# A change to a kernel

A Trainium2 kernel in raw Bass. Each change is traced through the code before it is run; then its result is given, and at the end why.

## The inputs

From the reference program:

~~~python
kernel_name = 'mk_perceiver_d1_seqx_r4_7ed362'
~~~

The reference program's inputs, by name, type and shape:

~~~text
x: float32 [1, 256, 512]
ctx_2048: float32 [1, 4096, 512]
mask_BxSx4224_bf0: bool [1, 256, 1056]
L0_xattn_wq: float32 [512, 512]
L0_xattn_wk: float32 [512, 512]
L0_xattn_wv: float32 [512, 512]
L0_xattn_wo: float32 [512, 512]
L0_attn_Wqa: float32 [512, 192]
L0_attn_g_qa: float32 [192]
L0_attn_Wqb: float32 [192, 3072]
L0_attn_Wkva: float32 [512, 192]
L0_attn_g_kva: float32 [128]
L0_attn_Wkvb: float32 [128, 4096]
L0_attn_Wo: float32 [2048, 512]
L0_ffn_router_w: float32 [512, 32]
L0_ffn_router_bias: float32 [32]
L0_ffn_w_gate: float32 [32, 512, 256]
L0_ffn_w_up: float32 [32, 512, 256]
L0_ffn_w_down: float32 [32, 256, 512]
L0_ffn_sw_gate: float32 [512, 512]
L0_ffn_sw_up: float32 [512, 512]
L0_ffn_sw_down: float32 [512, 512]
~~~

## The kernel

This version passes the check below. Parts that the changes do not touch are left out, as marked.

~~~python
from contextlib import ExitStack
import numpy as np
import concourse.bass as bass
from concourse import mybir
F32 = mybir.dt.float32
F32R = mybir.dt.float32r
ALU = mybir.AluOpType
ACT = mybir.ActivationFunctionType
AX = mybir.AxisListType.X
P = 128
T = 256
D = 512
NC = D // P
CTX = 4096
NG = CTX // 512
KEYS = CTX + T
HEADS, NOPE, ROPE, VDIM = 16, 128, 64, 128
Q_RANK, KV_RANK = 192, 128
QB = Q_RANK - P
PAIRS = HEADS // 2
E, GROUPS, TOP_GROUPS, TOP, I = 32, 8, 4, 8, 256
# ... lines 22 to 26 left out
XSCALE = 1.0 / float(np.sqrt(D))
MSCALE = float(NOPE + ROPE) ** -0.5
MASKED = -1e30
TAKEN = -3e38
T_WQ, T_WK, T_CT, T_WV, T_CN, T_WO, T_QKV, T_M = 0, 1, 2, 10, 11, 19, 20, 21
T_E = T_M + PAIRS
OFF = (0, 1280, 2304)
SLOT = 3072
X_SIZES = (1024, 1024)
Q_SIZES = (768, 768)
M_SIZES = (896, 1024)
# ... lines 38 to 52 stand in the diff
V_H = V_LN3 + 4
class Tile:
    def __init__(self, j, s):
        self.slot = s % 2
        self.loaded = (j + (s // 2 + 1)) * 16
        self.number = j * 2 + s
    def split(self, k):
        return self.number + 1 if k < 2 else self.number + (1 - T_E)
    def free(self, k):
        return self.number - 1 if k < 2 else self.number + (-1 - T_E)
def perceiver_layer(nc, x, small, wq, wk, wv, wo, ctx_t, ctx_n, w_qkv, w_rope, w_mla, w_exp, out):
    with ExitStack() as ctx:
        def sb(name, shape, dt=F32):
            return ctx.enter_context(nc.sbuf_tensor(name, shape, dt))
        def sem(name):
            return ctx.enter_context(nc.semaphore(name))
        bank = [ctx.enter_context(nc.psum_tensor(f"bank{b}", [P, 512], F32)) for b in range(8)]
        raw = sb("raw", [P, 2, SLOT])
        w_hi = sb("w_hi", [P, 2, SLOT], F32R)
        w_lo = sb("w_lo", [P, 2, SLOT], F32R)
        smalls = sb("smalls", [P, C_END])
        first_rows = sb("first_rows", [P, 2 * (D + P)])
        res = first_rows[:, :].rearrange("p (h n) -> p h n", h=2)[:, :, 0:D]
        ident = first_rows[:, D:D + P]
        zero_r = sb("zero_r", [P, P], F32R)
        xn = sb("xn", [P, 2, D])
# ... lines 79 to 104 stand in the diff
        def op(at, *shape):
            v = operands[:, at:at + int(np.prod(shape))]
            names = "abc"[:len(shape)]
            if len(shape) == 1:
                return v
# ... lines 110 to 118 stand in the diff
        kvc_hi, kvc_lo = ckr_hi[:, 0, :], ckr_lo[:, 0, :]
        kr_hi, kr_lo = ckr_hi[:, 1, :], ckr_lo[:, 1, :]
        mqk_hi, mqk_lo = op(4608, 2, 2, T), op(5632, 2, 2, T)
        mq_hi, mq_lo = mqk_hi[:, :, 0, :], mqk_lo[:, :, 0, :]
        mk_hi, mk_lo = mqk_hi[:, :, 1, :], mqk_lo[:, :, 1, :]
        mv_hi, mv_lo = op(7168, 2, 2, T), op(8192, 2, 2, T)
        mpt_hi, mpt_lo = op(9216, 2, 512), op(10240, 2, 512)
# ... lines 126 to 132 stand in the diff
        qkv_row = row(2176, 768).rearrange("p (h n) -> p h n", h=2)
        qc_row = row(640, 512).rearrange("p (h n) -> p h n", h=2)
        kvc_row = row(1408, 256).rearrange("p (h n) -> p h n", h=2)
# ... lines 136 to 158 left out
        used = [sem(f"used{k}") for k in range(3)]
        bank_full = [sem(f"bank_full{b}") for b in range(8)]
        ev_hi = sem("ev_hi")
        ev_lo = sem("ev_lo")
# ... lines 163 to 166 left out
        power_set = sem("power_set")
        var_ready = sem("var_ready")
        rstd_ready = sem("rstd_ready")
# ... lines 170 to 178 stand in the diff
        last_rope = sem("last_rope")
        rows_ready = sem("rows_ready")
        m_bias_ready = sem("m_bias_ready")
# ... lines 182 to 200 left out
        def split_hi(act, t, k, sizes, first=False):
            act.wait_ge((loaded_b if k else loaded_a)[t.slot], t.loaded)
            if not first:
                act.wait_ge(used[k], t.free(k))
            at, n = OFF[k], sizes[k]
            act.copy(w_hi[:, t.slot, at:at + n], raw[:, t.slot, at:at + n]).then_inc(hi_split[k], 1)
        def split_lo(eng, t, k, sizes):
            eng.wait_ge(hi_split[k], t.split(k))
            at, n = OFF[k], sizes[k]
            eng.tensor_tensor(w_lo[:, t.slot, at:at + n], raw[:, t.slot, at:at + n],
                              w_hi[:, t.slot, at:at + n].bitcast(F32), ALU.subtract) \
               .then_inc(lo_split[k], 1)
# ... lines 213 to 226 left out
        def out_hi(act, b, full, hi, n, rows=slice(0, P), at=0, scale=1.0):
            act.wait_ge(bank_full[b], full)
            act.activation(hi, bank[b][rows, at:at + n], ACT.Copy, scale=scale).then_inc(ev_hi, 1)
        def out_lo(dve, b, number, hi, lo, n, rows=slice(0, P), at=0):
            dve.wait_ge(ev_hi, number)
            dve.tensor_tensor(lo, bank[b][rows, at:at + n], hi.bitcast(F32), ALU.subtract) \
               .then_inc(ev_lo, 1)
        def flat(v):
            return v.rearrange("p a b -> p (a b)")
        def half(h):
            return slice(h * P, h * P + P)
        def chunks(v, b, h, rows, at, n):
            return v[rows, at:at + n, half(h)], bank[b][rows, 0:n * P].rearrange("p (c n) -> p c n", c=n)
        def half_hi(act, b, full, hi, h, n, rows=slice(0, P), at=0):
# ... lines 241 to 243 left out
        def half_lo(dve, b, number, hi, lo, h, n, rows=slice(0, P), at=0):
# ... lines 245 to 248 left out
        def tokens_hi(act, b, full, hi, h):
            for k in range(2):
                half_hi(act, b + k, full, hi, h, 2, at=2 * k)
        def tokens_lo(dve, b, number, hi, lo, h):
            for k in range(2):
                half_lo(dve, b + k, number + k, hi, lo, h, 2, at=2 * k)
# ... lines 255 to 266 left out
        def rope_keys(eng, h):
# ... lines 268 to 270 left out
            eng.tensor_tensor(kr_cos[h], raw_k, cos, ALU.mult).then_inc(kr_part, 1)
# ... lines 272 to 276 left out
            both = [P, 2, ROPE]
            eng.tensor_tensor(kr_row[:, h, :].rearrange("p (d n) -> p d n", d=2),
                              kr_cos[h].unsqueeze(1).broadcast_to(both), kr_sin[h].unsqueeze(1).broadcast_to(both),
                              ALU.add).then_inc(kr_done, 1)
        block = ctx.enter_context(nc.Block())
        @block.sync
        def _(sp):
            def load(t, src, sizes, first=False):
                for part, k, at, n in ((loaded_a, 0, 0, sizes[0]), (loaded_b, 1, sizes[0], sum(sizes[1:]))):
                    if not first:
                        sp.wait_ge(lo_split[k], t.free(k))
                    sp.dma_start(raw[:, t.slot, OFF[k]:OFF[k] + n], src[:, at:at + n]).then_inc(part[t.slot], 16)
# ... lines 289 to 296 left out
            sp.dma_start(rope_raw, w_rope[:, :, :]).then_inc(rope_w_loaded, 16)
# ... lines 298 to 314 left out
            for k, (h, at, n) in enumerate(((0, 0, 512), (1, 0, 256), (1, 256, 256))):
                sp.wait_ge(res_done, 4 + 2 * NE - 1 + k)
                sp.dma_start(out[:, h, at:at + n], res[:, h, at:at + n]).then_inc(stored, 16)
            sp.wait_ge(stored, 48)
        @block.tensor
        def _(pe):
            def product(o, a, b, start, stop, told=None):
                ins = pe.matmul(o, a[0], b[0], start=start, stop=False)
                if told is not None:
# ... lines 324 to 331 stand in the diff
                pe.wait_ge(lo_split[k], t.split(k))
            def wcols(t, at, n, rows=P):
                return w_hi[0:rows, t.slot, at:at + n], w_lo[0:rows, t.slot, at:at + n]
            def x_chunk(t, c, at=0, n=512):
                return wcols(t, OFF[c // 2] + (c % 2) * 512 + at, n)
            def transpose_half(src, h, b, ready_sem, count, told=None):
                pe.wait_ge(ready_sem, count)
                for c in range(NC):
                    ins = pe.transpose(bank[b + c // 2][:, (c % 2) * P:(c % 2) * P + P],
                                       src[:, h, c * P:c * P + P], ident)
                    if told is not None and c == 0:
                        ins.then_inc(told, 1)
                    if c % 2:
                        ins.then_inc(bank_full[b + c // 2], 1)
            def project_t(t, first_bank, told=None, split=None):
                for m in range(NC):
                    b = first_bank + m // 2
                    for c in range(NC):
                        if m == 0 and c % 2 == 0:
                            ready(t, c // 2)
                            if split is not None:
                                pe.wait_ge(ev_lo, split + c // 2)
                        ins = product(bank[b][:, (m % 2) * T:(m % 2) * T + T], x_chunk(t, c, m * P, P),
                                      (xt_hi[:, c, :], xt_lo[:, c, :]), c == 0, c == NC - 1,
                                      told if m == c == 0 else None)
                        if m == NC - 1 and c == 1:
# ... lines 358 to 379 stand in the diff
            def project_q():
                for c in range(NC):
                    if c % 2:
                        ready(Tile(0, T_WQ), c // 2)
                    else:
                        pe.wait_ge(wq_lo_split, c // 2 + 1)
                        pe.wait_ge(ev_lo, V_LN1 + 2 + c // 2)
                    for m in range(NC):
# ... lines 388 to 390 left out
                        if c == 1 and m == NC - 1:
                            ins.then_inc(used[0], 1)
# ... lines 393 to 400 left out
            for h in range(2):
                transpose_half(xn, h, 4 * h, xn_ready, h + 1)
                for _ in range(2 + 2 * h):
                    zeros(7, True)
            project_q()
            project_t(Tile(0, T_WK), 4, told=used[1])
# ... lines 407 to 423 stand in the diff
            score_group(0, 1)
# ... lines 425 to 482 stand in the diff
                pe.wait_ge(qc_ready, 2 * (h + 1))
                for c in range(2):
                    ins = pe.transpose(bank[4 + 3 * h][:, c * P:c * P + P], qc_row[:, h, c * P:c * P + P], ident)
                ins.then_inc(bank_full[4 + 3 * h], 1)
            def transpose_kv(h):
                pe.wait_ge(rows_ready, h + 1)
                pe.transpose(bank[5 + h][:, 0:P], kvc_row[:, h, :], ident)
                ins = pe.transpose(bank[5 + h][:, P:2 * P], kr_row[:, h, :], ident)
                ins.then_inc(bank_full[5 + h], 1)
            def qkv_half(h, midway):
                t = Tile(0, T_QKV)
                for c in range(NC):
                    if c % 2 == 0:
                        pe.wait_ge(ev_lo, V_LN2 + 2 * h + c // 2)
# ... lines 497 to 500 left out
                    if h == 1 and c == 1:
                        ins.then_inc(used[0], 1)
# ... lines 503 to 521 left out
            pe.wait_ge(ev_lo, V_C)
# ... lines 523 to 526 left out
            pe.wait_ge(ev_lo, V_C + 1)
# ... lines 528 to 547 left out
            def rope_scores(told=None):
                for h, at, n in ((1, 0, T), (0, T, P)):
                    for a, b in ((qr_hi, kr_hi), (qr_hi, kr_lo), (qr_lo, kr_hi)):
                        for hd in range(2):
                            rows = slice(hd * ROPE, hd * ROPE + ROPE)
                            ins = pe.matmul(bank[2 + hd][:, at:at + n], a[rows, h, :], b[rows, 0:n],
                                            start=h == 1 and a is qr_hi and b is kr_hi, stop=False,
                                            skip_group_check=True)
# ... lines 556 to 590 left out
            def pair_step(j, s, first_out=False):
# ... lines 592 to 613 left out
                normed, rope = j * 8 + 4 * s, j * 2 + (s + 2)
# ... lines 615 to 649 left out
            last = Tile(0, T_M + PAIRS - 1)
            ring = (PAIRS - 1) % 2
            def score_last():
# ... lines 653 to 661 left out
                for d in range(2):
                    for a, b in ((qr_hi, kr_hi), (qr_hi, kr_lo), (qr_lo, kr_hi)):
                        for hd in range(2):
                            h = hd ^ d
                            rows = slice(hd * ROPE, hd * ROPE + ROPE)
# ... lines 667 to 784 left out
            pe.wait_ge(ev_lo, V_H + 1)
# ... lines 786 to 799 left out
            def down_last():
                s = NE - 1
                t = Tile(0, T_E + s)
                pe.wait_ge(ev_lo, V_H + s)
                ready(t, 1)
                for h, b, at, n in ((0, 6, 0, 512), (1, 7, 0, 256), (1, 0, 256, 256)):
                    if b > 5:
                        pe.wait_ge(res_done, 2 * s + h + 1)
# ... lines 808 to 814 left out
        def _(act):
# ... lines 816 to 827 left out
            for b in range(2):
                out_hi(act, 4 + b, F45["k"], flat(k_hi[:, 2 * b:2 * b + 2, :]), 512)
            act.wait_ge(small_loaded, 16)
            act.copy(flat(rw_hi[:, :, :]), smalls[:, C_RW:C_RW + NC * E]).then_inc(consts_rounded, 1)
            act.wait_ge(rope_w_loaded, 16)
            for c in (slice(0, 2), slice(2, 4)):
                act.copy(rope_w[:, 0, c, :], rope_raw[:, c, :]).then_inc(rope_w_hi, 1)
            with act.Fori(0, NG // 2) as j:
# ... lines 836 to 880 stand in the diff
            tokens_hi(act, 4, F45["ln2"], xt_hi, 1)
            def compressed_q_hi(h):
                half_hi(act, 4 + 3 * h, (F67 if h else F45)["c"], qc_hi, h, 2)
            def compressed_kv_hi(h):
                half_hi(act, 5 + h, (F67 if h else F45)["c"], ckr_hi, h, 2)
            def rope_rows(h, g):
                b = h if g else 2 + h
                act.wait_ge(bank_full[b], (F01 if g else F23)["rope"])
                act.copy(q_raw[:, h, g * 512:g * 512 + 512], bank[b][:, :]).then_inc(q_raw_ready, 1)
# ... lines 890 to 902 left out
            def head_exps(j, s, hd):
                for i, (h, at, n) in enumerate(((1, 0, T), (0, T, P))):
# ... lines 905 to 907 left out
                    act.activation(p, p, ACT.Exp, bias=m_bias[:, k:k + 1], scale=-1.0,
                                   accum_out=m_sum[:, k:k + 1]).then_inc(m_exp, 1)
# ... lines 910 to 924 left out
            act.activation(qr_hi, bank[5][:, 0:T].rearrange("p (h n) -> p h n", h=2), ACT.Copy).then_inc(ev_hi, 1)
# ... lines 926 to 944 left out
            def last_exp(h, hd):
# ... lines 946 to 949 left out
                act.activation(p, p, ACT.Exp, bias=m_bias[:, k:k + 1], scale=-1.0,
                               accum_out=m_sum[:, k:k + 1]).then_inc(m_exp, 1)
# ... lines 952 to 1004 left out
        def _(dve):
            step = [0]
            def then(ins):
                step[0] += 1
                ins.then_inc(vec, 1)
                dve.wait_ge(vec, step[0])
# ... lines 1011 to 1017 left out
            def normalize(h, roots):
                dve.wait_ge(rstd_ready, roots)
                dve.tensor_scalar(xn[:, h, :], res[:, h, :], mean_var[:, h, 0:1], rstd[:, h:h + 1],
                                  ALU.subtract, ALU.mult).then_inc(xn_ready, 1)
            def add_to_residual(b, full, h, number):
                dve.wait_ge(bank_full[b + h], full)
                dve.tensor_tensor(res[:, h, :], bank[b + h][:, :], res[:, h, :], ALU.add) \
                   .then_inc(res_done, 1)
                dve.wait_ge(res_done, number)
# ... lines 1027 to 1042 left out
            split_pair_lo(V_Q, 2, q_hi, q_lo)
            for k in range(2):
                split_lo(dve, Tile(0, T_CT), k, X_SIZES)
            split_pair_lo(V_K, 4, k_hi, k_lo)
            dve.wait_ge(consts_rounded, 1)
            dve.tensor_tensor(flat(rw_lo[:, :, :]), smalls[:, C_RW:C_RW + NC * E],
                              flat(rw_hi[:, :, :]).bitcast(F32), ALU.subtract).then_inc(rw_split, 1)
            for k, c in enumerate((slice(0, 2), slice(2, 4))):
# ... lines 1051 to 1097 stand in the diff
                dve.tensor_scalar(xn[:, h, :], res[:, h, :], mean_var[:, h, 0:1], None, ALU.subtract) \
                   .then_inc(xn_ready, 1)
                dve.tensor_scalar(var_eps[:, h:h + 1], mean_var[:, h, 1:2], LN_EPS, None, ALU.add) \
                   .then_inc(var_ready, 1)
            def gained_q(h):
                dve.wait_ge(bank_full[2 + h], F23["qkv"])
                both = [P, 2, QB]
                dve.tensor_tensor(qc_row[:, h, 0:P], bank[2 + h][:, 0:P], smalls[:, C_GQ:C_GQ + P],
                                  ALU.mult).then_inc(qc_ready, 1)
                dve.tensor_tensor(qc_row[:, h, P:2 * P].rearrange("p (d n) -> p d n", d=2),
                                  bank[2 + h][:, P:Q_RANK].unsqueeze(1).broadcast_to(both),
                                  smalls[:, C_GQ + P:C_GQ + Q_RANK].unsqueeze(1).broadcast_to(both),
                                  ALU.mult).then_inc(qc_ready, 1)
# ... lines 1111 to 1122 left out
            def kv_rows(h):
                dve.wait_ge(rstd_ready, 5 + h)
                dve.wait_ge(kr_done, h + 1)
                dve.scalar_tensor_tensor(out=kvc_row[:, h, :], in0=qkv_row[:, h, Q_RANK:Q_RANK + KV_RANK],
                                         scalar=rstd[:, 3 + 2 * h:4 + 2 * h], in1=smalls[:, C_GKV:C_GKV + KV_RANK],
                                         op0=ALU.mult, op1=ALU.mult).then_inc(rows_ready, 1)
            def query_scales():
                roots = rstd[:, 2:6].rearrange("p (h k) -> p h k", k=2)[:, :, 0]
                then(dve.tensor_tensor(q_root[:, :], roots, rstd[:, 0:2], ALU.mult))
                dve.tensor_scalar(q_neg[:, :], q_root[:, :], -MSCALE, None, ALU.mult).then_inc(q_scale_ready, 1)
                dve.wait_ge(q_scale_ready, 1)
            def compressed_q_lo(h):
# ... lines 1135 to 1149 stand in the diff
            gained_q(0)
            scaled_rows(0)
            mean_square(0, 0)
# ... lines 1153 to 1170 left out
            def head_bias(j, s, hd):
                dve.wait_ge(bank_full[2 + hd], j * 4 + (F23["scores"] + 2 * s))
                for h, at, n in ((1, 0, T), (0, T, P)):
                    masked_scores(2 + hd, at, n, pair_probs[:, hd, at:at + n], h, 2 * hd + h)
            def head_normalize(j, s, hd):
                dve.wait_ge(m_exp, j * 8 + (4 * s + 2 * hd + 2))
                k = slice(2 * hd, 2 * hd + 2)
                dve.reciprocal(m_inv[:, k], m_sum[:, k]).then_inc(m_inv_ready, 1)
                dve.wait_ge(m_inv_ready, j * 4 + (2 * s + hd + 1))
                for h, at, n in ((1, 0, T), (0, T, P)):
                    v = pair_probs[:, hd, at:at + n]
                    dve.tensor_scalar(v, v, m_inv[:, 2 * hd + h:2 * hd + h + 1], None, ALU.mult).then_inc(m_norm, 1)
# ... lines 1183 to 1367 left out
            def last_add():
                s = NE - 1
                for h, b, full, at, n in ((0, 6, F6["moe"] + s // 2, 0, 512), (1, 7, F7["moe"] + s // 2, 0, 256),
                                          (1, 0, F01["moe"] + NE // 2, 256, 256)):
                    dve.wait_ge(bank_full[b], full)
                    dve.wait_ge(res_done, 3 + 2 * s + h)
                    dve.scalar_tensor_tensor(out=res[:, h, at:at + n], in0=bank[b][:, 0:n], scalar=weights[:, h, s:s + 1],
                                             in1=res[:, h, at:at + n], op0=ALU.mult, op1=ALU.add).then_inc(res_done, 1)
# ... lines 1376 to 1393 left out
        def _(pool):
# ... lines 1395 to 1398 left out
            pool.memset(zero_r.bitcast(F32)[:, :], 0.0).then_inc(zeroed, 1)
            pool.memset(power[:, :], -0.5).then_inc(power_set, 1)
# ... lines 1401 to 1406 stand in the diff
                root(3 + h, h, 1)
            pool.wait_ge(lo_split[1], Tile(0, T_QKV).split(1))
            split_lo(pool, Tile(0, T_M), 1, M_SIZES)
# ... lines 1410 to 1412 left out
            for pair in range(1, PAIRS):
# ... lines 1414 to 1417 left out
                else:
                    pool.wait_ge(bank_full[3], F23["pt"] + 2 * (pair - 2))
# ... lines 1420 to 1422 left out
def _rope_tables():
    half = np.arange(0, ROPE, 2, dtype=np.float32) / np.float32(ROPE)
# ... lines 1425 to 1431 left out
def kernel(**inputs):
# ... lines 1433 to 1435 left out
    rows = np.zeros((P, 2, D + P), np.float32)
# ... lines 1437 to 1441 left out
    for at, table in ((C_COS, cos), (C_SIN, sin)):
# ... lines 1443 to 1470 left out
        return np.stack(np.split(w, 2, axis=axis))
# ... lines 1472 to 1490 left out
~~~

## The check

Each version is built for the chip and then run in the instruction-level simulator with its race detector on. The run must end, and the outputs must be finite and agree with the reference within bounds. A version can fail by a data race, a semaphore race, a deadlock, NaN or inf, wrong values, a read of memory that it has not written, or a refusal by the build. The simulator fills memory that was never written with NaN and refuses most reads of bytes that still belong to an earlier tile.

## Change 1, to the kernel above

~~~diff
--- before.py
+++ after.py
@@ -38,15 +38,17 @@
 E_SIZES = (1280, 1024, 768)
 C_MASK, C_COS, C_SIN, C_RW, C_BIAS, C_GQ, C_GKV, C_TIE = 0, 256, 512, 768, 896, 960, 1152, 1280
 C_END = C_TIE + 2 * GROUPS * GROUPS
-F01 = dict(ln1=1, s_even=2, s_new=6, pt_even=7, ot=11, ln2=12, rope=13, y=14, ln3=15, h_t=16, moe=16)
-F23 = dict(q=1, s_odd=2, pt_new=6, pt_odd=7, ot=11, qkv=12, rope=13, scores=14, pt=15, ln3=30, moe=30)
+F01 = dict(ln1=1, s_even=2, ln2=8, rope=9, y=10, ln3=11, h_t=12, moe=12)
+F0 = dict(s_new=6, sums=7)
+F1 = dict(tops=6, top_all=7)
+F23 = dict(q=1, s_odd=2, o=6, qkv=7, rope=8, scores=9, pt=10, ln3=25, moe=25)
 F45 = dict(ln1=1, k=2, v=3, wo=4, ln2=5, c=6)
 F4 = dict(qk=7, o_last=15, rows=16, moe=17)
 F5 = dict(rope_t=7, o=8, o_last=15, rows=16, moe=17)
-F67 = dict(pv=1, c=2, rows=11)
+F67 = dict(o=1, c=2, rows=11)
 F6 = dict(v=3, router=12, moe=13)
 F7 = dict(qk=3, score=12, moe=13)
-V_LN1, V_Q, V_K, V_V, V_PT, V_OT, V_LN2, V_C, V_M0 = 1, 5, 7, 9, 11, 29, 33, 37, 41
+V_LN1, V_Q, V_K, V_P0, V_V, V_PN, V_P1, V_OT, V_LN2, V_C, V_M0 = 1, 5, 7, 9, 12, 14, 15, 22, 26, 30, 34
 V_MLA = V_M0 + 4
 PER_PAIR = 6
 V_LN3 = V_MLA + (PAIRS - 1) * PER_PAIR + 4
@@ -79,26 +81,22 @@
         var_eps = sb("var_eps", [P, 6])
         power = sb("power", [P, 6])
         rstd = sb("rstd", [P, 6])
-        neg_max = sb("neg_max", [P, 2])
-        exp_bias = sb("exp_bias", [P, 2])
+        top_row = sb("top_row", [P, 2])
+        row_sum = sb("row_sum", [P, 2])
         weights = sb("weights", [P, 2, NE])
         xt_hi = sb("xt_hi", [P, NC, T], F32R)
         xt_lo = sb("xt_lo", [P, NC, T], F32R)
-        probs = sb("probs", [P, 2, 2, 512])
-        o_row = sb("o_row", [P, 2, D])
+        rope_raw = sb("rope_raw", [P, 4, 512])[:, :, :]
+        tops = sb("tops", [P, 4, T])
         rw_hi = sb("rw_hi", [P, NC, E], F32R)
         rw_lo = sb("rw_lo", [P, NC, E], F32R)
         stat = sb("stat", [P, 2, 6])
         mean_var = sb("mean_var", [P, 2, 2])
-        row_max = sb("row_max", [P, 2, NG + 1])
-        sums = sb("sums", [P, 2, NG + 1])
-        row_sum = sb("row_sum", [P, 2])
         row_inv = sb("row_inv", [P, 2])
         m_bias = sb("m_bias", [P, 4])
         m_sum = sb("m_sum", [P, 4])
         m_inv = sb("m_inv", [P, 4])
         rope_w = sb("rope_w", [P, 2, 4, 512], F32R)
-        rope_raw = probs[:, :, :, :].rearrange("p a b n -> p (a b) n")
         q_neg = sb("q_neg", [P, 2])
         q_root = sb("q_root", [P, 2])
         operands = sb("operands", [P, 11776], F32R)
@@ -110,9 +108,10 @@
             return v.rearrange(f"p ({' '.join(names)}) -> p {' '.join(names)}",
                                **dict(zip(names[1:], shape[1:])))
         q_hi, q_lo = op(0, NC, T), op(1024, NC, T)
-        k_hi, k_lo = op(2048, NC, T), op(3072, NC, T)
-        v_hi, v_lo = op(4096, 2, D), op(5120, 2, D)
-        pt_hi, pt_lo = op(6144, 2, 2, 512), op(8192, 2, 2, 512)
+        k_hi, k_lo = op(2064, NC, T), op(3088, NC, T)
+        v_hi, v_lo = op(4112, 2, D), op(5136, 2, D)
+        pt_hi, pt_lo = op(6272, 2, 4, T), op(8320, 2, 4, T)
+        new_pt_hi, new_pt_lo = op(10368, 2, T), op(10880, 2, T)
         ot_hi, ot_lo = op(0, NC, T), op(1024, NC, T)
         qc_hi, qc_lo = op(2048, 2, T), op(2560, 2, T)
         ckr_hi, ckr_lo = op(3072, 2, T), op(3840, 2, T)
@@ -126,7 +125,13 @@
         qr_hi, qr_lo = mpt_hi[:, :, 384:512], mpt_lo[:, :, 384:512]
         mo_hi, mo_lo = op(6656, 2, T), op(11264, 2, T)
         h_hi, h_lo = op(0, 2, 512), op(1024, 2, 512)
-        scores = sb("scores", [P, 2, KEYS])
+        score_rows = sb("score_rows", [P, 2 * KEYS])
+        scores = score_rows[:, :].rearrange("p (h n) -> p h n", h=2)
+        def by_keys(at, n):
+            return score_rows[:, at:at + n * T].rearrange("p (k t) -> p k t", t=T)
+        new_keys = by_keys(CTX * 2, 2)
+        top_pair, top, top_all = tops[:, 0:2, :], tops[:, 2, :], tops[:, 3, :]
+        total_parts = xn[:, :, :].rearrange("p h (k t) -> p (h k) t", t=T)
         def row(at, n):
             return scores[:, 0, at:at + n]
         squares = row(1664, 320), row(2944, 320)
@@ -170,9 +175,14 @@
         xn_ready = sem("xn_ready")
         s_copied = sem("s_copied")
         s_max = sem("s_max")
-        bias_ready = sem("bias_ready")
+        top_ready = sem("top_ready")
+        top_row_ready = sem("top_row_ready")
+        top_shared = sem("top_shared")
+        lowered = sem("lowered")
+        lowered_late = sem("lowered_late")
         p_ready = sem("p_ready")
-        o_ready = sem("o_ready")
+        summed = sem("summed")
+        totals = sem("totals")
         res_done = sem("res_done")
         kr_part = sem("kr_part")
         kr_done = sem("kr_done")
@@ -324,8 +334,10 @@
                     ins.then_inc(told, 1)
                 pe.matmul(o, a[0], b[1], start=False, stop=False)
                 return pe.matmul(o, a[1], b[0], start=False, stop=stop)
-            def added(o, a, b, start, stop):
-                pe.matmul(o, a[0], b[0], start=start, stop=False, skip_group_check=True)
+            def added(o, a, b, start, stop, told=None):
+                ins = pe.matmul(o, a[0], b[0], start=start, stop=False, skip_group_check=True)
+                if told is not None:
+                    ins.then_inc(told, 1)
                 pe.matmul(o, a[0], b[1], start=False, stop=False, skip_group_check=True)
                 return pe.matmul(o, a[1], b[0], start=False, stop=stop, skip_group_check=True)
             def ready(t, k):
@@ -358,22 +370,6 @@
                             ins.then_inc(used[0], 1)
                     if m % 2:
                         ins.then_inc(bank_full[b], 1)
-            def project_rows(t, a_hi, a_lo, first_bank, width=512, told=None, split=None, midway=(None, None)):
-                for h in range(2):
-                    for c in range(NC):
-                        if split is not None and c % 2 == 0:
-                            pe.wait_ge(ev_lo, split + 2 * h + c // 2)
-                        if h == 0 and c % 2 == 0:
-                            ready(t, c // 2)
-                        w = wcols(t, OFF[c // 2] + (c % 2) * width, width)
-                        ins = product(bank[first_bank + h][:, 0:width],
-                                      (a_hi[:, c, half(h)], a_lo[:, c, half(h)]), w, c == 0, c == NC - 1,
-                                      told if h == c == 0 else None)
-                        if h == 1 and c == 1:
-                            ins.then_inc(used[0], 1)
-                        if c == 1 and midway[h] is not None:
-                            midway[h]()
-                    ins.then_inc(bank_full[first_bank + h], 1)
             def zeros(b, stop):
                 pe.matmul(bank[b][:, :].rearrange("p (a b) -> p a b", a=4), zero_r[:, :],
                           zero_r[:, :].unsqueeze(1).broadcast_to([P, 4, P]), start=True, stop=stop)
@@ -407,17 +403,18 @@
             pe.wait_ge(ev_lo, V_Q + 1)
             def score_group(j, s):
                 t = Tile(j, T_CT + s)
-                for h in range(2):
-                    b = 2 * (s % 2) + h
+                for pair in range(2):
+                    b = 2 * (s % 2) + pair
                     if not isinstance(j, int):
-                        pe.wait_ge(s_copied, j * 4 + (2 * s + h - 3))
+                        pe.wait_ge(s_copied, j * 4 + (2 * s + pair - 3))
                     for c in range(NC):
-                        if h == 0 and c % 2 == 0:
+                        if pair == 0 and c % 2 == 0:
                             ready(t, c // 2)
-                        ins = product(bank[b][:, :], (q_hi[:, c, half(h)], q_lo[:, c, half(h)]),
-                                      x_chunk(t, c), c == 0, c == NC - 1,
-                                      used[1] if h == c == 0 else None)
-                        if h == 1 and c == 1:
+                        for k in range(2):
+                            ins = added(bank[b][:, k * T:k * T + T], x_chunk(t, c, (2 * pair + k) * P, P),
+                                        (q_hi[:, c, :], q_lo[:, c, :]), c == k == 0, c == NC - 1,
+                                        used[1] if pair == c == k == 0 else None)
+                        if pair == 1 and c == 1:
                             ins.then_inc(used[0], 1)
                     ins.then_inc(bank_full[b], 1)
             score_group(0, 0)
@@ -425,58 +422,114 @@
             with pe.Fori(1, NG // 2) as j:
                 score_group(j, 0)
                 score_group(j, 1)
-            for h in range(2):
-                pe.wait_ge(s_copied, 2 * (NG - 2) + h + 1)
-                for c in range(NC):
-                    ins = product(bank[h][:, 0:T], (q_hi[:, c, half(h)], q_lo[:, c, half(h)]),
-                                  (k_hi[:, c, :], k_lo[:, c, :]), c == 0, c == NC - 1,
-                                  used[1] if h == c == 0 else None)
-                ins.then_inc(bank_full[h], 1)
-            project_rows(Tile(0, T_WV), xt_hi, xt_lo, 4)
-            def transpose_probs(ring, exps, blocks=4, told=None):
+            pe.wait_ge(s_copied, 2 * (NG - 2) + 1)
+            for c in range(NC):
+                for k in range(2):
+                    ins = added(bank[0][:, k * T:k * T + T], (k_hi[:, c, half(k)], k_lo[:, c, half(k)]),
+                                (q_hi[:, c, :], q_lo[:, c, :]), c == k == 0, c == NC - 1,
+                                used[1] if c == k == 0 else None)
+            ins.then_inc(bank_full[0], 1)
+            def transpose_tops():
+                pe.wait_ge(top_ready, 1)
                 for h in range(2):
-                    pe.wait_ge(p_ready, exps + (h + 1))
-                    for k in range(blocks):
-                        ins = pe.transpose(bank[2 * ring + h][:, k * P:k * P + P],
-                                           probs[:, ring, h, k * P:k * P + P], ident)
-                        if told is not None and h == k == 0:
-                            ins.then_inc(told, 1)
-                    ins.then_inc(bank_full[2 * ring + h], 1)
-            def times_values(ring, t, number, last=False, midway=None):
+                    ins = pe.transpose(bank[1][:, half(h)], top[:, half(h)], ident)
+                ins.then_inc(bank_full[1], 1)
+            def share_tops():
+                pe.wait_ge(top_row_ready, 1)
                 for h in range(2):
-                    pe.wait_ge(ev_lo, number + h)
+                    ins = pe.transpose(bank[1][:, T + h * P:T + h * P + P],
+                                       top_row[:, h:h + 1].broadcast_to([P, P]), ident)
+                ins.then_inc(bank_full[1], 1)
+            def project_values():
+                t = Tile(0, T_WV)
+                for h in range(2):
+                    for c in range(NC):
+                        if h == 0 and c % 2 == 0:
+                            ready(t, c // 2)
+                        ins = product(bank[4 + h][:, :], (xt_hi[:, c, half(h)], xt_lo[:, c, half(h)]),
+                                      x_chunk(t, c), c == 0, c == NC - 1)
+                        if h == 1 and c == 1:
+                            ins.then_inc(used[0], 1)
+                        if h == 0 and c == 1:
+                            transpose_tops()
+                    ins.then_inc(bank_full[4 + h], 1)
+                    if h == 0:
+                        share_tops()
+            project_values()
+            out_banks = 6, 7, 2, 3
+            def context_chunk(t, k, m):
+                return x_chunk(t, k, m * P, P)
+            def times_first():
+                t = Tile(0, T_CN)
+                for k in range(4):
+                    pe.wait_ge(ev_lo, V_P0 + min(k, 2))
+                    if k % 2 == 0:
+                        ready(t, k // 2)
+                    for m in range(NC):
+                        ins = product(bank[out_banks[m]][:, 0:T], context_chunk(t, k, m),
+                                      (pt_hi[:, 0, k, :], pt_lo[:, 0, k, :]), k == 0, False,
+                                      used[1] if k == m == 0 else None)
+                    if k == 1:
+                        ins.then_inc(used[0], 1)
+                ins.then_inc(used[1], 1)
+            def times_new():
+                pe.wait_ge(ev_lo, V_PN)
+                for k in range(2):
+                    for m in range(NC):
+                        product(bank[out_banks[m]][:, 0:T], (v_hi[:, k, m * P:m * P + P], v_lo[:, k, m * P:m * P + P]),
+                                (new_pt_hi[:, k, :], new_pt_lo[:, k, :]), False, False)
+            def times_context(j, s):
+                t = Tile(j, T_CN + s)
+                pe.wait_ge(ev_lo, j * 2 + (V_P1 + s - 1))
+                for k in range(4):
+                    if k % 2 == 0:
+                        ready(t, k // 2)
+                    for m in range(NC):
+                        ins = product(bank[out_banks[m]][:, 0:T], context_chunk(t, k, m),
+                                      (pt_hi[:, s % 2, k, :], pt_lo[:, s % 2, k, :]), False, False)
+                    if k == 1:
+                        ins.then_inc(used[0], 1)
+                ins.then_inc(used[1], 1)
+            def transpose_totals():
+                pe.wait_ge(totals, 2)
+                for h in range(2):
+                    ins = pe.transpose(bank[0][:, half(h)], total_parts[:, 0, half(h)], ident)
+                ins.then_inc(bank_full[0], 1)
+            def times_last():
+                s = NG - 1
+                t = Tile(0, T_CN + s)
+                pe.wait_ge(ev_lo, V_P1 + s - 1)
+                for m in range(NC):
+                    if m == NC - 1:
+                        transpose_totals()
                     for k in range(4):
-                        if h == 0 and k % 2 == 0:
+                        if m == 0 and k % 2 == 0:
                             ready(t, k // 2)
-                        ins = product(bank[6 + h][:, :], (pt_hi[:, ring, h, k * P:k * P + P],
-                                                          pt_lo[:, ring, h, k * P:k * P + P]),
-                                      x_chunk(t, k), False, last and k == 3)
-                        if h == 1 and k == 1:
+                        ins = product(bank[out_banks[m]][:, 0:T], context_chunk(t, k, m),
+                                      (pt_hi[:, s % 2, k, :], pt_lo[:, s % 2, k, :]), False, k == 3)
+                        if m == NC - 1 and k == 1:
                             ins.then_inc(used[0], 1)
-                            if midway is not None:
-                                midway()
-                    if last:
-                        ins.then_inc(bank_full[6 + h], 1)
-                if not last:
-                    ins.then_inc(used[1], 1)
-            transpose_probs(1, 0, blocks=2, told=used[1])
-            transpose_probs(0, 2)
-            for h in range(2):
-                pe.wait_ge(ev_lo, V_PT + h)
-                for k in range(2):
-                    product(bank[6 + h][:, :], (pt_hi[:, 1, h, k * P:k * P + P], pt_lo[:, 1, h, k * P:k * P + P]),
-                            (v_hi[:, k, :], v_lo[:, k, :]), k == 0, False)
+                    ins.then_inc(bank_full[out_banks[m]], 1)
+            times_first()
+            times_new()
             with pe.Fori(0, NG // 2 - 1) as j:
-                transpose_probs(1, j * 4 + 4)
-                times_values(0, Tile(j, T_CN), j * 4 + (V_PT + 2))
-                transpose_probs(0, j * 4 + 6)
-                times_values(1, Tile(j, T_CN + 1), j * 4 + (V_PT + 4))
-            transpose_probs(1, 2 * NG)
-            times_values(0, Tile(0, T_CN + 6), V_PT + 14)
-            times_values(1, Tile(0, T_CN + 7), V_PT + 16, last=True,
-                         midway=lambda: transpose_half(o_row, 0, 0, o_ready, 1))
-            project_rows(Tile(0, T_WO), ot_hi, ot_lo, 4, told=used[1], split=V_OT,
-                         midway=(lambda: transpose_half(o_row, 1, 2, o_ready, 2), None))
+                times_context(j, 1)
+                times_context(j, 2)
+            times_last()
+            def project_out():
+                t = Tile(0, T_WO)
+                for h in range(2):
+                    for c in range(NC):
+                        if h == 0:
+                            pe.wait_ge(ev_lo, V_OT + c)
+                            if c % 2 == 0:
+                                ready(t, c // 2)
+                        ins = product(bank[4 + h][:, :], (ot_hi[:, c, half(h)], ot_lo[:, c, half(h)]),
+                                      x_chunk(t, c), c == 0, c == NC - 1, used[1] if h == c == 0 else None)
+                        if h == 1 and c == 1:
+                            ins.then_inc(used[0], 1)
+                    ins.then_inc(bank_full[4 + h], 1)
+            project_out()
             def rest(k):
                 return slice(k * QB, k * QB + QB)
             def transpose_q(h):
@@ -836,45 +889,52 @@
                 for s in range(2):
                     for k in range(2):
                         split_hi(act, Tile(j, T_CT + s + 1), k, X_SIZES)
-                    for h in range(2):
-                        b = 2 * s + h
+                    for pair in range(2):
+                        b = 2 * s + pair
                         act.wait_ge(bank_full[b], j + (F01["s_even"] if s == 0 else F23["s_odd"]))
-                        act.copy(scores[:, h, bass.ds(j * 1024 + s * 512, 512)], bank[b][:, :]) \
+                        act.copy(score_rows[:, bass.ds(j * 2048 + (s * 1024 + pair * 512), 512)], bank[b][:, :]) \
                            .then_inc(s_copied, 1)
-            for h in range(2):
-                act.wait_ge(bank_full[h], F01["s_new"])
-                act.copy(scores[:, h, CTX:KEYS], bank[h][:, 0:T]).then_inc(s_copied, 1)
             for k in range(2):
                 split_hi(act, Tile(0, T_CN), k, X_SIZES)
-            def exps(ring, at, n, sum_at):
-                for h in range(2):
-                    act.activation(probs[:, ring, h, 0:n], scores[:, h, at], ACT.Exp, bias=exp_bias[:, h:h + 1],
-                                   scale=XSCALE, accum_out=sums[:, h, sum_at]).then_inc(p_ready, 1)
-            def probs_hi(ring, full, n=512):
-                for h in range(2):
-                    out_hi(act, 2 * ring + h, full, pt_hi[:, ring, h, 0:n], n)
-            act.wait_ge(bias_ready, 1)
-            exps(1, slice(CTX, KEYS), T, slice(NG, NG + 1))
-            exps(0, slice(0, 512), 512, slice(0, 1))
+            act.wait_ge(bank_full[0], F0["s_new"])
+            act.copy(flat(new_keys), bank[0][:, :]).then_inc(s_copied, 1)
+            def exps(v):
+                act.activation(v, v, ACT.Exp, scale=XSCALE).then_inc(p_ready, 1)
+            def probs_hi(ps, hi, v):
+                act.wait_ge(p_ready, ps)
+                act.copy(hi, v).then_inc(ev_hi, 1)
+            for i, (at, n) in enumerate(((0, 1), (1, 1), (2, 2))):
+                act.wait_ge(lowered, i + 1)
+                v = score_rows[:, at * T:(at + n) * T]
+                exps(v)
+                probs_hi(i + 1, flat(pt_hi[:, 0, at:at + n, :]), v)
+            act.copy(top_all, bank[1][:, T:2 * T]).then_inc(top_shared, 1)
             for b in range(2):
                 out_hi(act, 4 + b, F45["v"], v_hi[:, b, :], 512)
-            probs_hi(1, F23["pt_new"], T)
-            exps(1, slice(512, 1024), 512, slice(1, 2))
-            probs_hi(0, F01["pt_even"])
+            act.wait_ge(lowered, 4)
+            exps(flat(new_keys))
+            probs_hi(4, flat(new_pt_hi[:, :, :]), flat(new_keys))
+            split_hi(act, Tile(0, T_CN + 1), 0, X_SIZES)
+            act.wait_ge(lowered, 5)
+            exps(score_rows[:, 1024:2048])
+            probs_hi(5, flat(pt_hi[:, 1, :, :]), score_rows[:, 1024:2048])
+            split_hi(act, Tile(0, T_CN + 1), 1, X_SIZES)
             with act.Fori(0, NG // 2 - 1) as j:
-                for s in range(2):
-                    exps(s, bass.ds(j * 1024 + (s + 2) * 512, 512), 512, bass.ds(j * 2 + (s + 2), 1))
-                    probs_hi(1 - s, j + (F23["pt_odd"] if s == 0 else F01["pt_even"] + 1))
-                    for k in range(2):
-                        split_hi(act, Tile(j, T_CN + s + 1), k, X_SIZES)
-            probs_hi(1, F23["pt_odd"] + 3)
-            for s in (NG - 1, NG):
-                for k in range(2):
-                    split_hi(act, Tile(0, T_CN + s), k, X_SIZES)
-            tokens_hi(act, 0, F01["ot"], ot_hi, 0)
+                for s in (2, 3):
+                    t = Tile(j, T_CN + s)
+                    v = score_rows[:, bass.ds(j * 2048 + s * 1024, 1024)]
+                    act.wait_ge(lowered_late, j * 2 + (s - 1))
+                    exps(v)
+                    split_hi(act, t, 0, X_SIZES)
+                    act.wait_ge(used[1], t.free(1))
+                    probs_hi(j * 2 + (s + 4), flat(pt_hi[:, s % 2, :, :]), v)
+                    split_hi(act, t, 1, X_SIZES)
+            for k in range(2):
+                split_hi(act, Tile(0, T_WO), k, X_SIZES)
+            for c, (b, full) in enumerate(((6, F67["o"]), (7, F67["o"]), (2, F23["o"]), (3, F23["o"]))):
+                out_hi(act, b, full, ot_hi[:, c, :], T)
             for k in range(2):
                 split_hi(act, Tile(0, T_QKV), k, Q_SIZES)
-            tokens_hi(act, 2, F23["ot"], ot_hi, 1)
             split_hi(act, Tile(0, T_M), 0, M_SIZES)
             tokens_hi(act, 0, F01["ln2"], xt_hi, 0)
             split_hi(act, Tile(0, T_M), 1, M_SIZES)
@@ -1051,47 +1111,77 @@
                 dve.wait_ge(rope_w_hi, k + 1)
                 dve.tensor_tensor(rope_w[:, 1, c, :], rope_raw[:, c, :], rope_w[:, 0, c, :].bitcast(F32),
                                   ALU.subtract).then_inc(rope_w_lo, 1)
+            dve.memset(top_pair, TAKEN).then_inc(s_max, 1)
             with dve.Fori(0, NG // 2) as j:
                 for s in range(2):
                     for k in range(2):
                         split_lo(dve, Tile(j, T_CT + s + 1), k, X_SIZES)
-                    for h in range(2):
-                        dve.wait_ge(s_copied, j * 4 + (2 * s + h + 1))
-                        dve.tensor_reduce(row_max[:, h, bass.ds(j * 2 + s, 1)],
-                                          scores[:, h, bass.ds(j * 1024 + s * 512, 512)], AX, ALU.max) \
+                    for pair in range(2):
+                        n = 2 * s + pair + 1
+                        dve.wait_ge(s_copied, j * 4 + n)
+                        dve.wait_ge(s_max, j * 4 + n)
+                        dve.tensor_tensor(flat(top_pair), flat(top_pair),
+                                          score_rows[:, bass.ds(j * 2048 + (s * 1024 + pair * 512), 512)], ALU.max) \
                            .then_inc(s_max, 1)
-            for h in range(2):
-                dve.wait_ge(s_copied, 2 * NG + h + 1)
-                dve.tensor_reduce(row_max[:, h, NG:NG + 1], scores[:, h, CTX:KEYS], AX, ALU.max) \
-                   .then_inc(s_max, 1)
-            dve.wait_ge(s_max, 2 * NG + 2)
-            then(dve.tensor_reduce(neg_max[:, :], row_max[:, :, :], AX, ALU.max, negate=True))
-            dve.tensor_scalar(exp_bias[:, :], neg_max[:, :], XSCALE, None, ALU.mult).then_inc(bias_ready, 1)
             for k in range(2):
                 split_lo(dve, Tile(0, T_CN), k, X_SIZES)
+            dve.wait_ge(bank_full[0], F0["s_new"])
+            dve.wait_ge(s_max, 2 * NG + 1)
+            dve.tensor_tensor(flat(top_pair), flat(top_pair), bank[0][:, :], ALU.max).then_inc(s_max, 1)
+            dve.wait_ge(s_max, 2 * NG + 2)
+            dve.tensor_tensor(top, top_pair[:, 0, :], top_pair[:, 1, :], ALU.max).then_inc(top_ready, 1)
+            dve.wait_ge(bank_full[1], F1["tops"])
+            dve.tensor_reduce(top_row[:, :], bank[1][:, 0:T].rearrange("p (h k) -> p h k", h=2), AX, ALU.max) \
+               .then_inc(top_row_ready, 1)
+            def lower(v, n):
+                both = [P, n, T]
+                dve.tensor_tensor(v, v, bank[1][:, T:2 * T].unsqueeze(1).broadcast_to(both), ALU.subtract) \
+                   .then_inc(lowered, 1)
+            def probs_lo(number, hi, lo, v):
+                dve.wait_ge(ev_hi, number)
+                dve.tensor_tensor(lo, v, hi.bitcast(F32), ALU.subtract).then_inc(ev_lo, 1)
+            def first_lo(i, at, n):
+                probs_lo(V_P0 + i, pt_hi[:, 0, at:at + n, :], pt_lo[:, 0, at:at + n, :], by_keys(at * T, n))
+            dve.wait_ge(bank_full[1], F1["top_all"])
+            lower(by_keys(0, 1), 1)
+            lower(by_keys(T, 1), 1)
+            first_lo(0, 0, 1)
+            lower(by_keys(2 * T, 2), 2)
+            first_lo(1, 1, 1)
+            first_lo(2, 2, 2)
+            dve.wait_ge(s_copied, 2 * NG + 1)
+            lower(new_keys, 2)
+            lower(by_keys(1024, 4), 4)
             for b in range(2):
                 out_lo(dve, 4 + b, V_V + b, v_hi[:, b, :], v_lo[:, b, :], 512)
-            def probs_lo(ring, number, n=512):
-                for h in range(2):
-                    out_lo(dve, 2 * ring + h, number + h, pt_hi[:, ring, h, 0:n], pt_lo[:, ring, h, 0:n], n)
-            probs_lo(1, V_PT, T)
-            probs_lo(0, V_PT + 2)
+            probs_lo(V_PN, new_pt_hi[:, :, :], new_pt_lo[:, :, :], new_keys)
+            split_lo(dve, Tile(0, T_CN + 1), 0, X_SIZES)
+            probs_lo(V_P1, pt_hi[:, 1, :, :], pt_lo[:, 1, :, :], by_keys(1024, 4))
+            split_lo(dve, Tile(0, T_CN + 1), 1, X_SIZES)
             with dve.Fori(0, NG // 2 - 1) as j:
-                for s in range(2):
-                    probs_lo(1 - s, j * 4 + (V_PT + 4 + 2 * s))
-                    for k in range(2):
-                        split_lo(dve, Tile(j, T_CN + s + 1), k, X_SIZES)
-            probs_lo(1, V_PT + 16)
-            for s in (NG - 1, NG):
-                for k in range(2):
-                    split_lo(dve, Tile(0, T_CN + s), k, X_SIZES)
-            dve.wait_ge(p_ready, 2 * (NG + 1))
-            then(dve.tensor_reduce(row_sum[:, :], sums[:, :, :], AX, ALU.add))
-            then(dve.reciprocal(row_inv[:, :], row_sum[:, :]))
-            def normalize_output(h):
-                dve.wait_ge(bank_full[6 + h], F67["pv"])
-                dve.tensor_scalar(o_row[:, h, :], bank[6 + h][:, :], row_inv[:, h:h + 1], None, ALU.mult) \
-                   .then_inc(o_ready, 1)
+                for s in (2, 3):
+                    t = Tile(j, T_CN + s)
+                    split_lo(dve, t, 0, X_SIZES)
+                    probs_lo(j * 2 + (V_P1 + s - 1), flat(pt_hi[:, s % 2, :, :]), flat(pt_lo[:, s % 2, :, :]),
+                             score_rows[:, bass.ds(j * 2048 + s * 1024, 1024)])
+                    split_lo(dve, t, 1, X_SIZES)
+            for k in range(2):
+                split_lo(dve, Tile(0, T_WO), k, X_SIZES)
+            def total_rows():
+                dve.wait_ge(summed, NG)
+                dve.tensor_tensor(total_parts[:, 0:2, :], total_parts[:, 0:2, :], total_parts[:, 2:4, :], ALU.add) \
+                   .then_inc(totals, 1)
+                dve.wait_ge(totals, 1)
+                dve.tensor_tensor(total_parts[:, 0, :], total_parts[:, 0, :], total_parts[:, 1, :], ALU.add) \
+                   .then_inc(totals, 1)
+                dve.wait_ge(bank_full[0], F0["sums"])
+                then(dve.tensor_reduce(row_sum[:, :], bank[0][:, 0:T].rearrange("p (h k) -> p h k", h=2), AX, ALU.add))
+                then(dve.reciprocal(row_inv[:, :], row_sum[:, :]))
+            def add_attended(h):
+                dve.wait_ge(bank_full[4 + h], F45["wo"])
+                dve.scalar_tensor_tensor(out=res[:, h, :], in0=bank[4 + h][:, :], scalar=row_inv[:, h:h + 1],
+                                         in1=res[:, h, :], op0=ALU.mult, op1=ALU.add).then_inc(res_done, 1)
+                dve.wait_ge(res_done, h + 1)
             def center(h):
                 then(dve.bn_stats(stat[:, h, :], res[:, h, :]))
                 then(dve.bn_aggr(mean_var[:, h, :], stat[:, h, :]))
@@ -1135,15 +1225,14 @@
                 half_lo(dve, 4 + 3 * h, V_C + h, qc_hi, qc_lo, h, 2)
             def compressed_kv_lo(h):
                 half_lo(dve, 5 + h, V_C + 2 + h, ckr_hi, ckr_lo, h, 2)
-            normalize_output(0)
-            tokens_lo(dve, 0, V_OT, ot_hi, ot_lo, 0)
-            normalize_output(1)
-            split_lo(dve, Tile(0, T_QKV), 0, Q_SIZES)
-            tokens_lo(dve, 2, V_OT + 2, ot_hi, ot_lo, 1)
-            split_lo(dve, Tile(0, T_QKV), 1, Q_SIZES)
-            add_to_residual(4, F45["wo"], 0, 1)
+            total_rows()
+            for c, b in enumerate((6, 7, 2, 3)):
+                out_lo(dve, b, V_OT + c, ot_hi[:, c, :], ot_lo[:, c, :], T)
+            for k in range(2):
+                split_lo(dve, Tile(0, T_QKV), k, Q_SIZES)
+            add_attended(0)
             center(0)
-            add_to_residual(4, F45["wo"], 1, 2)
+            add_attended(1)
             tokens_lo(dve, 0, V_LN2, xt_hi, xt_lo, 0)
             center(1)
             tokens_lo(dve, 4, V_LN2 + 2, xt_hi, xt_lo, 1)
@@ -1401,6 +1490,28 @@
             pool.wait_ge(power_set, 1)
             for h in range(2):
                 root(h + 1, h, 1)
+            def lower(g):
+                v = by_keys(g * 1024, 4)
+                pool.tensor_tensor(v, v, top_all.unsqueeze(1).broadcast_to([P, 4, T]), ALU.subtract) \
+                    .then_inc(lowered_late, 1)
+            def add_up(g):
+                pool.wait_ge(p_ready, g + 4)
+                pool.wait_ge(summed, g)
+                pool.tensor_tensor(total_parts, total_parts, by_keys(g * 1024, 4), ALU.add).then_inc(summed, 1)
+            pool.wait_ge(top_shared, 1)
+            pool.wait_ge(s_copied, 2 * NG)
+            lower(2)
+            lower(3)
+            pool.wait_ge(p_ready, 5)
+            pool.tensor_tensor(total_parts, by_keys(0, 4), by_keys(1024, 4), ALU.add).then_inc(summed, 1)
+            lower(4)
+            pool.wait_ge(summed, 1)
+            pool.tensor_tensor(total_parts[:, 0:2, :], total_parts[:, 0:2, :], new_keys, ALU.add).then_inc(summed, 1)
+            for g in range(2, NG - 3):
+                lower(g + 3)
+                add_up(g)
+            for g in range(NG - 3, NG):
+                add_up(g)
             pool.wait_ge(lo_split[0], Tile(0, T_QKV).split(0))
             split_lo(pool, Tile(0, T_M), 0, M_SIZES)
             for h in range(2):
~~~

### Trace

1. Hunks in order.
- Counters: F01 loses entries, F0/F1 are new, F23 and V_* are renumbered.
- Buffers: `top_row`, `tops`, own `rope_raw`; `probs`, `o_row` removed.
- `operands` offsets for k, v, pt, new_pt.
- `score_rows`, `new_keys`, `total_parts` (alias of `xn`).
- Seven new semaphores.
- `added` gains `told`; `project_rows` removed.
- PE: key-major scores, new scores in bank 0, top transposes in bank 1, outputs in banks 6, 7, 2, 3, totals in bank 0.
- ACT: copies, in-place exps, `top_all`.
- DVE: running max, `lower`, `probs_lo`, `total_rows`, `add_attended`.
- Pool: `lower`, `add_up`.

2. Space. `rope_raw` (8 KiB) replaces `probs` (8 KiB), and `tops` (4 KiB) replaces `o_row` (4 KiB). In `operands`, pt covers 6272 to 10368 and new_pt ends at 11392, below 11776. k ends at 4112 and v at 6160, so none overlap.

3. ev_hi and ev_lo. After K (7, 8), ACT issues three `probs_hi` (9 to 11), v (12, 13), new (14), group 1 (15), six loop trips (16 to 21) and ot (22 to 25). DVE issues its lo parts in the same order. This matches V_P0=9, V_V=12, V_PN=14, V_P1=15, V_OT=22, V_LN2=26. `times_context` waits for 15 and 16 at j=0 and for 19 and 20 at j=2. `times_last` waits for 21. The sequence agrees.

4. bank_full. Bank 0: ln1 1, scores 2 to 5, s_new 6, sums 7, ln2 8. Bank 1: tops 6, top_all 7, ln2 8. Banks 2 and 3: s_odd 2 to 5, o 6, qkv 7. Banks 6 and 7: o 1. All equal the new constants.

5. used[1]. The old stretch gave 1+1+7+1 = 10 increments. The new one gives s_new 1, `times_first` 2, `times_context` 6, `project_out` 1, also 10. Is a pt slot overwritten while PE reads it? At j=0, s=2 the tile number is 13, and `act.wait_ge(used[1], t.free(1))` needs 12, the increment on the last matmul of `times_first`. At j=2, s=3 the number is 18 and the wait is 17, the end of group 5, the previous user of slot 1. `pt_lo` is written behind ev_hi, so the same wait covers it.

6. Cycles. `transpose_tops` waits for `top_ready`. DVE reaches that after `split_lo(T_CN)`, which needs ACT's split, which needs used = 10. used[0] gets there in score group 7 and used[1] at the first s_new matmul, both ahead of the PE wait. The split of tile 12 needs used[0] = 11 from `project_values` and used[1] = 11 from the first matmul of `times_first`, which needs only ev_lo 9 and tile 11. ACT needs `lowered_late` g−1 for group g. Pool issues `lower(g+3)` before `add_up(g)`, so it stays ahead. `summed` runs 1, 2, then 3 to 8, and DVE waits for NG = 8. No cycle forms.

7. Accumulation flags. In `score_group` only `c == k == 0` starts. The Trainium skill ("PSUM — Partial Sum Buffer") states that a later group in disjoint columns finds its bits clear and overwrites, so k=1 is right. Each output bank starts at `k == 0` in `times_first`, and the interleaved transposes go to banks 0 and 1, which hold no open group.

8. Values. `top` is the maximum over chunks per key lane and token. The transpose and reduce give `top_row[token, h]`, and the broadcast transpose spreads it over partitions. Totals add 4+4 chunks, the 2 new chunks, then groups 2 to 7. `row_inv` is a per-token factor and is applied after the linear WO product. On a step-0 operand of a PE transpose the Trainium skill does not say, so the verdict does not rest on it.

9. Aliases and first reads. `top_pair` is set by the memset and guarded by `s_max`. `total_parts` is first written whole by Pool after `p_ready` 5, long after the ln1 transposes read `xn`. `center` rewrites `xn` after DVE has passed `bank_full[0]` = 7, the completion of `transpose_totals`. Pool touches only SBUF. Pool's `lower(2)` follows `top_shared`, which follows all DVE maxima. `ot_hi` over `q_hi` follows `bank_full[6]`. Each of these has its wait.

10. PE writes against readers. s_new into bank 0 waits `s_copied` 13, the copy of group 6 pair 0. `transpose_tops` into bank 1 follows `s_max` 18 and thus `s_copied` 16. `share_tops` follows `top_row_ready`. `transpose_totals` follows `totals` 2, after DVE's own read and its `s_copied` 17 wait. These are ordered.

11. Bank 0, two readers. ACT: `act.wait_ge(bank_full[0], F0["s_new"])`, then `act.copy(flat(new_keys), bank[0][:, :])`. DVE: the same wait, `wait_ge(s_max, 2 * NG + 1)`, then `tensor_tensor(..., bank[0][:, :], ALU.max)`. Does anything order the two? DVE's `dve.wait_ge(s_copied, 2 * NG + 1)` stands later, after `first_lo(2, 2, 2)`. The latest ACT event DVE has seen is `hi_split[1]` of tile 11, which precedes the copy. ACT waits on nothing from DVE until `lowered`, after the copy. Both engines therefore read all 128 partitions of bank 0 unordered, released by the same increment. The Trainium skill ("PSUM — Partial Sum Buffer") states that two engines on one bank and quadrant collide, a ScalarE read with a VectorE read included, and that colliding reads return wrong data. The old DVE code took its maximum from the SBUF copy behind `s_copied`; the new code reads the bank itself.

12. Bank 1, the same pattern. `act.copy(top_all, bank[1][:, T:2 * T])` follows `lowered` 3 and the third `probs_hi`. DVE does `first_lo(2, 2, 2)` behind ev_hi 11, that same `probs_hi`, then `lower(new_keys, 2)` and `lower(by_keys(1024, 4), 4)`, both reading `bank[1][:, T:2 * T]`. DVE never waits on `top_shared`, and ACT's `lowered` 4 wait comes after its copy. This is a second unordered ACT and DVE pair on one bank.

13. Weighing. Counts, slots, flags and values close. Two unordered cross-engine PSUM accesses remain, and the lack of ordering holds on every schedule. The bank 0 pair of step 11 is met first, the bank 1 pair next. Both are read against read, so a pass remains possible if the detector counts only pairs with a write. The forecast is a PSUM bank conflict on bank 0.

Verdict before the run: it fails with a data race (chance of passing: 30 in 100).

### Result

The version failed with a data race.

~~~text
PsumBankConflict: PSUM bank conflict (core 0): DVE READ(bank0) and the earlier Activation READ(bank0) both use PSUM bank 0, partitions 0-31, and nothing orders them: the earlier instruction is Activation instruction #54 and engine DVE is only synchronized with Activation instructions through #53.
Prior Instruction I-2217 : ACT TensorCopy wait:S[bank_full0]>=6 out=[dt.float32@score_rows_set+8192:[[8704, 128], [1, 512]]] in=[dt.float32@bank0_set:[[512, 128], [1, 512]]]  update:S[s_copied]++1
Current Instruction I-2834 : DVE TensorTensor wait:S[s_max]>=17 out=[dt.float32@tops_set:[[1024, 128], [1, 512]]] in=[dt.float32@tops_set:[[1024, 128], [1, 512]], dt.float32@bank0_set:[[512, 128], [1, 512]]] op=AluOpType.max  update:S[s_max]++1
~~~

## Trying a fix

Step 11 found it: Activation #54 (I-2217) and DVE I-2834 both read bank0 after `bank_full0`>=6, while DVE is synchronized only through #53. DVE needs `s_copied` 17 before its maximum. Step 12's bank 1 pair needs `top_shared` 1 before `lower(new_keys, 2)`.

~~~diff
--- before.py
+++ after.py
@@ -1127,4 +1127,5 @@
                 split_lo(dve, Tile(0, T_CN), k, X_SIZES)
             dve.wait_ge(bank_full[0], F0["s_new"])
+            dve.wait_ge(s_copied, 2 * NG + 1)
             dve.wait_ge(s_max, 2 * NG + 1)
             dve.tensor_tensor(flat(top_pair), flat(top_pair), bank[0][:, :], ALU.max).then_inc(s_max, 1)
@@ -1150,5 +1151,5 @@
             first_lo(1, 1, 1)
             first_lo(2, 2, 2)
-            dve.wait_ge(s_copied, 2 * NG + 1)
+            dve.wait_ge(top_shared, 1)
             lower(new_keys, 2)
             lower(by_keys(1024, 4), 4)
~~~

The first wait puts ACT's bank 0 copy before DVE's maximum, and still covers the later write of `new_keys`. The second puts the `top_all` copy before DVE's last two reads of bank 1. ACT reaches that copy after `lowered` 3, which DVE has already given, and its bank 0 copy ahead of any `lowered` wait, so neither wait closes a cycle. No count or buffer moves. A hidden fault in the new Pool sums or the broadcast transpose remains the main risk, but a pass is likelier. Chance of passing: 77 in 100.

The patched version passed the check.

The run confirms that the two waits together let the check pass; the bank 1 wait was not tested alone, and the patched version was not run on a chip. It cures the fault and gives up the overlap of DVE's bank 0 read with ACT's copy. "DVE's last two reads of bank 1" is false: `tokens_lo(dve, 0, V_LN2, xt_hi, xt_lo, 0)` reads it later. The `bank_full[0]` wait before the maximum is now redundant.

## Why change 1 failed

The rule comes from the Trainium skill ("PSUM — Partial Sum Buffer"): two engines on one bank and quadrant collide, read against read included. On a chip the run would be harmed when the reads overlap, with status 1004 and mostly wrong read data. In the original kernel DVE reduced the SBUF copy behind `s_copied` and left the bank to ACT.

The trace in hindsight. Step 11 decided it, and step 12 gave the second pair of the same kind. Step 3 is wrong in speaking of six loop trips: `Fori(0, NG // 2 - 1)` makes three trips of two groups each, and its counts 16 to 21 hold.

The result settles the doubt of step 13: the checker reports a read against a read. The build accepted the step-0 transpose operand left open in step 8, and the patched version passed with it; its behaviour on a chip is not run. The bank 1 pair of step 12 was not reported, and the patched version orders it.

Steps 3 to 6 took their starting counts (K at 7 and 8, the ln1 and q increments, the earlier `used` increments) from constants, since several of those lines are left out.

To carry over. When a change makes a second engine read a PSUM bank directly instead of its SBUF copy, check that one reader waits, directly or through another engine, on the other's completion wherever both read the same 32-partition quadrant; a shared wait on the matmul's semaphore does not order the two. Check every bank that gains a second reader, since reads collide with reads.
